# A change to a kernel

A Trainium2 kernel in Tile. Each change is traced through the code before it is run; then its result is given, and at the end why.

## The inputs

From the reference program:

~~~python
kernel_name = 'mk_conv_seq_d4_conv_nhwc64_106bd7'
~~~

The reference program's inputs, by name, type and shape:

~~~text
x: float32 [4, 64, 64, 64]
L0_conv_Wq: float32 [64, 64]
L0_conv_bq: float32 [64]
L0_conv_Wk: float32 [64, 64]
L0_conv_bk: float32 [64]
L0_conv_Wv: float32 [64, 64]
L0_conv_bv: float32 [64]
L0_conv_gamma: float32 [1]
L1_conv_ln1_g: float32 [64]
L1_conv_ln1_b: float32 [64]
L1_conv_pw1_w: float32 [64, 256]
L1_conv_pw1_b: float32 [256]
L1_conv_dw_w: float32 [3, 3, 1, 256]
L1_conv_dw_b: float32 [256]
L1_conv_sca_w: float32 [128, 128]
L1_conv_sca_b: float32 [128]
L1_conv_pw2_w: float32 [128, 64]
L1_conv_pw2_b: float32 [64]
L1_conv_beta: float32 [1, 1, 1, 64]
L1_conv_ln2_g: float32 [64]
L1_conv_ln2_b: float32 [64]
L1_conv_pw3_w: float32 [64, 256]
L1_conv_pw3_b: float32 [256]
L1_conv_pw4_w: float32 [128, 64]
L1_conv_pw4_b: float32 [64]
L1_conv_gamma: float32 [1, 1, 1, 64]
L3_conv_g_W: float32 [64, 32]
L3_conv_g_b: float32 [32]
L3_conv_phi_W: float32 [64, 32]
L3_conv_phi_b: float32 [32]
L3_conv_theta_W: float32 [64, 32]
L3_conv_theta_b: float32 [32]
L3_conv_w_W: float32 [32, 64]
L3_conv_w_b: float32 [64]
L3_conv_gamma: float32 [64]
L3_conv_beta: float32 [64]
~~~

## The kernel

This version passes the check below. Parts that the changes do not touch are left out, as marked.

~~~python
from contextlib import ExitStack
import concourse.bass as bass
import concourse.tile as tile
from concourse import mybir
from concourse.masks import make_identity
from concourse._compat import with_exitstack
F32 = mybir.dt.float32
AF = mybir.ActivationFunctionType
ALU = mybir.AluOpType
AX = mybir.AxisListType
PSUM = bass.MemoryType.PSUM
@with_exitstack
def general_path(ctx: ExitStack, tc: tile.TileContext, a: dict, out: bass.AP):
    nc = tc.nc
    B, H, W, C = a["x"].shape
    N = H * W
    assert (B, H, W, C) == (4, 64, 64, 64)
    EPS1, EPS3 = 1e-6, 1e-3
    const = ctx.enter_context(tc.tile_pool(name="const", bufs=1))
    keep = ctx.enter_context(tc.tile_pool(name="keep", bufs=1))
    big = ctx.enter_context(tc.tile_pool(name="big", bufs=3))
    xp = ctx.enter_context(tc.tile_pool(name="xp", bufs=3))
    wk = ctx.enter_context(tc.tile_pool(name="wk", bufs=8))
    vp = ctx.enter_context(tc.tile_pool(name="vp", bufs=1))
    sm = ctx.enter_context(tc.tile_pool(name="sm", bufs=3))
    pp = ctx.enter_context(tc.tile_pool(name="pp", bufs=2, space=PSUM))
    pa = ctx.enter_context(tc.tile_pool(name="pa", bufs=2, space=PSUM))
    def new_ps():
        return pp.tile([128, 1024], F32, tag="ps", name="ps")
    def new_acc():
        return pa.tile([128, 1024], F32, tag="acc", name="acc")
    def new_wk():
        return wk.tile([128, 1024], F32, tag="wk", name="wk")
    def new_big():
        return big.tile([128, 66 * 66], F32, tag="big", name="big")
    def new_x():
        return xp.tile([128, 32 * 65], F32, tag="x", name="x")[:, 0:2048]
    def new_xp():
        t = xp.tile([128, 32 * 65], F32, tag="x", name="x")
        return t.rearrange("p (w h) -> p w h", h=65)
# ... lines 41 to 43 left out
    xr = keep.tile([128, 2, N], F32, name="xr")
    wy = keep.tile([128, 2, W, C], F32, name="wy")
# ... lines 46 to 50 left out
    ident = const.tile([128, 128], F32, name="ident")
    make_identity(nc, ident)
    jmat = const.tile([128, 128], F32, name="jmat")
# ... lines 54 to 56 left out
    cmat = const.tile([128, 128], F32, name="cmat")
    nc.vector.tensor_sub(cmat, ident, jmat)
    bnmat = const.tile([128, 128], F32, name="bnmat")
    nc.gpsimd.memset(bnmat, 1.0 / (B * N))
    ones = const.tile([128, 64], F32, name="ones")
    nc.gpsimd.memset(ones, 1.0)
    eps1 = const.tile([128, 1], F32, name="eps1")
    nc.gpsimd.memset(eps1, EPS1)
    eps3 = const.tile([128, 1], F32, name="eps3")
# ... lines 66 to 74 left out
    for nm in names64 + names32 + names128:
# ... lines 76 to 81 left out
        col[nm] = n_rows
        n_rows += v.shape[0] // 128 if nm in names128 else 1
    rows = const.tile([n_rows, 128], F32, name="rows")
    nc.gpsimd.memset(rows, 0.0)
# ... lines 86 to 97 left out
    vec = const.tile([128, n_rows], F32, name="vec")
    ps = new_ps()
# ... lines 100 to 104 left out
    def V(nm, i=0, lo=0, hi=128):
        k = col[nm] + i
        return vec[lo:hi, k : k + 1]
    gam0 = const.tile([128, 1], F32, name="gam0")
# ... lines 109 to 111 left out
    def bcast_rows(nm):
        n = a[nm].shape[0]
        t = const.tile([128, n], F32, name="bc_" + nm)
        nc.gpsimd.dma_start(
            out=t, in_=a[nm].rearrange("(o n) -> o n", o=1).to_broadcast([128, n])
        )
        return t
# ... lines 119 to 123 left out
    def load2(nm):
        n = a[nm].shape[1]
        t = const.tile([128, n], F32, name="w_" + nm)
        for d in range(2):
            nc.gpsimd.dma_start(out=t[64 * d : 64 * d + 64, :], in_=a[nm])
        return t
# ... lines 130 to 133 left out
    def doubled(nm):
        n = a[nm].shape[1]
        t = const.tile([128, 2, 64], F32, name="d_" + nm)
        if n < 64:
            nc.gpsimd.memset(t, 0.0)
        for d in range(2):
            for e in range(2):
                nc.gpsimd.dma_start(out=t[64 * d : 64 * d + 64, e, 0:n], in_=a[nm])
        return t.rearrange("p e n -> p (e n)")
# ... lines 143 to 146 left out
    sca = const.tile([128, 128], F32, name="sca")
    nc.gpsimd.dma_start(out=sca, in_=a["L1_conv_sca_w"])
    pw2 = const.tile([128, C], F32, name="pw2")
    nc.gpsimd.dma_start(out=pw2, in_=a["L1_conv_pw2_w"])
    pw4 = const.tile([128, C], F32, name="pw4")
    nc.gpsimd.dma_start(out=pw4, in_=a["L1_conv_pw4_w"])
    www = const.tile([128, 65], F32, name="www")
# ... lines 154 to 157 left out
    diag = const.tile([128, 9, 128], F32, name="diag")
    for k in range(9):
        nc.vector.tensor_scalar_mul(diag[:, k, :], ident, V("L1_conv_dw_w", 2 * k))
    pwb = const.tile([128, 2, 2], F32, name="pwb")
# ... lines 162 to 164 left out
        ps = new_ps()
# ... lines 166 to 168 left out
    resb = const.tile([128, 2], F32, name="resb")
    nc.vector.tensor_mul(resb[:, 0:1], V("L1_conv_pw2_b"), V("L1_conv_beta"))
    nc.vector.tensor_mul(resb[:, 1:2], V("L1_conv_pw4_b"), V("L1_conv_gamma"))
    def load_x(bp):
        xs = [new_x(), new_x()]
        for g in range(4):
# ... lines 175 to 179 left out
            v = ps.rearrange("p (i b h) -> p i b h", i=8, b=2)
            for i, copy in enumerate((nc.vector.tensor_copy, nc.scalar.copy)):
                dst = xs[i][:, bass.ts(g, 512)].rearrange("p (i h) -> p i h", h=H)
                copy(dst, v[:, :, i, :])
        return xs
    def tok(x, s, j):
        if len(x.shape) == 3:
            return x[64 * s : 64 * s + 64, bass.ts(j, 8), 0:64]
        return x[64 * s : 64 * s + 64, bass.ts(j, 512)]
    def layer0(x):
# ... lines 190 to 198 left out
        v = vp.tile([128, 32, C], F32, tag="v", name="v")
        for s in range(2):
# ... lines 201 to 213 left out
            )
        acc = [new_acc(), new_acc()]
        before = None
        for t in range(33):
            now = None
            if t < 32:
                e = [new_wk() for _ in range(4)]
                nmx = sm.tile([128, 4], F32, tag="nmx", name="nmx")
                sums = sm.tile([128, 4], F32, tag="sums", name="sums")
                vq = sm.tile([128, 4, C], F32, tag="vq", name="vq")
                now = (t, e, vq)
            for g in range(4):
                if now:
                    ps = new_ps()
                    for r in range(2):
                        rows_ = slice(64 * r, 64 * r + 64)
                        mm(
                            ps[:, bass.ts(r, 512)],
                            q[rows_, bass.ts(t, 128)],
                            k[rows_, bass.ts(4 * r + g, 512)],
                            start=True,
                            stop=True,
# ... lines 236 to 238 left out
                if before:
                    tb, eb, vb = before
                    for r in range(2):
                        mm(
                            acc[g // 2][64 * r : 64 * r + 64, bass.ts(g % 2, 512)],
                            vb[:, g, :],
                            eb[g][:, bass.ts(r, 512)],
# ... lines 246 to 248 left out
            if now:
                nm = sm.tile([128, 1], F32, tag="nm", name="nm")
                nc.vector.tensor_reduce(nm, nmx, AX.X, ALU.min)
                wr = sm.tile([128, 4], F32, tag="wr", name="wr")
                act(wr, nmx, AF.Exp, bias=nm, scale=-1.0)
                tot = sm.tile([128, 1], F32, tag="tot", name="tot")
                prod = sm.tile([128, 4], F32, tag="prod", name="prod")
                stt(prod, sums, 1.0, wr, ALU.mult, ALU.mult, accum_out=tot)
                rec = sm.tile([128, 1], F32, tag="rec", name="rec")
                nc.vector.reciprocal(rec, tot)
                nc.vector.tensor_scalar_mul(wr, wr, rec)
                nc.vector.tensor_mul(
# ... lines 261 to 265 left out
        for i in range(2):
            xs = x[:, bass.ts(i, 1024)]
            stt(xs, acc[i], gam0, xs, ALU.mult, ALU.add)
    def norm(x, g):
        y = new_xp()
        for j in range(4):
# ... lines 272 to 277 left out
            act(t[:, 512:1024], ps[:, 512:1024], AF.Sqrt, bias=eps1)
            nc.vector.reciprocal(t[:, 0:512], t[:, 512:1024])
            stt(
                y[:, bass.ts(j, 8), 0:64],
# ... lines 282 to 288 left out
    def layer1(x):
# ... lines 290 to 316 left out
        ysum = sm.tile([128, 4], F32, tag="ysum", name="ysum")
        for j in range(4):
            w0 = 16 * j
            y2 = yg[:, w0 : w0 + 16, :]
            for k in range(9):
                win = pads[1][:, w0 + k % 3 : w0 + k % 3 + 16, k // 3 : k // 3 + 64]
                wt = V("L1_conv_dw_w", 2 * k + 1)
                if k == 0:
                    nc.vector.tensor_scalar(y2, win, wt, V("L1_conv_dw_b", 1), ALU.mult, ALU.add)
                else:
                    stt(y2, win, wt, y2, ALU.mult, ALU.add)
            ps = new_ps()
# ... lines 329 to 347 left out
        ytot = sm.tile([128, 1], F32, tag="ytot", name="ytot")
        nc.vector.tensor_reduce(ytot, ysum, AX.X, ALU.add)
        ps = new_ps()
        mm(ps[:, 0:1], sca, ytot, start=True, stop=True)
        ch = sm.tile([128, 1], F32, tag="ch", name="ch")
        nc.vector.tensor_scalar(ch, ps[:, 0:1], 1.0 / N, V("L1_conv_sca_b"), ALU.mult, ALU.add)
        pw2s = sm.tile([128, C], F32, tag="pw2s", name="pw2s")
# ... lines 355 to 397 left out
    def neg_max(nmr, lhs, rhs, chunks):
        mx = sm.tile([128, 8, 4], F32, tag="mx", name="mx")
# ... lines 400 to 405 left out
        nm = sm.tile([128, 8], F32, tag="nm8", name="nm8")
        nc.vector.tensor_reduce(nm, mx, AX.X, ALU.max, negate=True)
        ps = new_ps()
        nc.tensor.transpose(ps[0:8, 0:128], nm, ident)
        nc.vector.tensor_copy(nmr, ps[0:8, 0:128])
    def layer2(x, b):
        bp, p0 = b // 2, 64 * (b % 2)
        nc.gpsimd.memset(x[:, :, 64:65], 1.0)
        ko, qm = new_big(), new_big()
        nc.gpsimd.memset(ko[64:65, 0:N], 1.0)
        for g in range(4):
            ps = new_ps()
            for i in range(8):
                nc.tensor.transpose(ps[0:64, bass.ts(i, 128)], x[:, 8 * g + i, 0:64], ident)
            nc.vector.tensor_copy(ko[0:64, bass.ts(g, 1024)], ps[0:64, :])
            nc.scalar.copy(qm[0:64, bass.ts(g, 1024)], ps[0:64, :])
        def maxima(ib):
            nmr = sm.tile([8, 128], F32, tag="nmr", name="nmr")
            neg_max(
                nmr,
                lambda r, ic: ko[0:64, bass.ts(ic, 128)],
                lambda r, jc: ko[0:64, bass.ts(jc, 512)],
                range(8 * ib, 8 * ib + 8),
            )
            nc.sync.dma_start(
                out=qm[64:65, bass.ts(ib, 1024)].rearrange("o (t n) -> o t n", t=8), in_=nmr
            )
        maxima(0)
        for ib in range(4):
            if ib < 3:
                maxima(ib + 1)
            acc = new_acc()
            before = None
            for jc in range(33):
                now = None
                if jc < 32:
                    ps = new_ps()
                    for r in range(2):
                        mm(
                            ps[:, bass.ts(r, 512)],
                            ko[0:65, bass.ts(jc, 128)],
                            qm[0:65, bass.ts(2 * ib + r, 512)],
                            start=True,
# ... lines 449 to 453 left out
                if before:
                    jb, eb = before
                    for r in range(2):
                        mm(
                            acc[0:65, bass.ts(r, 512)],
                            x[:, jb, :],
                            eb[:, bass.ts(r, 512)],
                            start=jb == 0,
                            stop=jb == 31,
                        )
                before = now
            o = new_wk()
            nc.vector.tensor_copy(o[0:65, :], acc[0:65, :])
            ps = new_ps()
            for r in range(2):
# ... lines 469 to 475 left out
            rec = new_wk()
            nc.vector.reciprocal(rec[0:64, :], ps[0:64, :])
            nc.vector.tensor_mul(o[0:64, :], o[0:64, :], rec[0:64, :])
            cols = bass.ts(ib, 1024)
            nc.vector.tensor_add(xr[p0 : p0 + 64, bp, cols], o[0:64, :], ko[0:64, cols])
    def layer3(b):
        bp, p0 = b // 2, 64 * (b % 2)
        x = new_x()
        for g in range(2):
# ... lines 485 to 491 left out
            nc.vector.tensor_copy(x[:, 1024 * g : 1024 * g + 512], ps[:, 0:512])
            nc.scalar.copy(x[:, 1024 * g + 512 : 1024 * g + 1024], ps[:, 512:1024])
        th, ph = new_big(), new_big()
        for s in range(2):
            for j in range(4):
# ... lines 497 to 500 left out
                nc.vector.tensor_scalar_add(th[:, cols], ps[:, 0:512], V("L3_conv_theta_b"))
                act(ph[:, cols], ps[:, 512:1024], AF.Identity, bias=V("L3_conv_phi_b"))
        gx = vp.tile([128, 32, 33], F32, tag="gx", name="gx")
        nc.gpsimd.memset(gx[:, :, 32:33], 1.0)
# ... lines 505 to 519 left out
        def maxima(nb):
            nmr = sm.tile([8, 128], F32, tag="nmr", name="nmr")
            neg_max(
                nmr,
                lambda r, ic: th[64 * r : 64 * r + 32, bass.ts(ic, 128)],
                lambda r, jc: ph[64 * r : 64 * r + 32, bass.ts(jc, 512)],
                range(8 * nb, 8 * nb + 8),
            )
# ... lines 528 to 534 left out
        for nb in range(4):
            if nb < 3:
                maxima(nb + 1)
            acc = new_acc()
            before = None
            for mc in range(33):
                now = None
                if mc < 32:
                    ps = new_ps()
                    for r in range(2):
                        rows_ = slice(64 * r, 64 * r + 33)
                        mm(
                            ps[:, bass.ts(r, 512)],
                            ph[rows_, bass.ts(mc, 128)],
                            th[rows_, bass.ts(2 * nb + r, 512)],
                            start=True,
                            stop=True,
# ... lines 552 to 555 left out
                if before:
                    mb, eb = before
                    for r in range(2):
                        mm(
                            acc[64 * r : 64 * r + 33, bass.ts(r, 512)],
                            gx[:, mb, :],
                            eb[:, bass.ts(r, 512)],
# ... lines 563 to 567 left out
            for r in range(2):
                rows_ = slice(64 * r, 64 * r + 33)
                nc.vector.tensor_copy(y[rows_, 0:512], acc[rows_, bass.ts(r, 512)])
            for r in range(2):
                rows_ = slice(64 * r, 64 * r + 33)
                ps = new_ps()
                pv = ps[p0 : p0 + 64, :].rearrange("p (i n) -> p i n", n=128)
                for i in range(8):
                    mm(pv[:, i, 0:65], y[rows_, bass.ts(i, 64)], www[rows_, :], start=True, stop=True)
                rec = sm.tile([128, 8], F32, tag="rec8", name="rec8")[p0 : p0 + 64, :]
                nc.vector.reciprocal(rec, pv[:, :, 64])
                w0 = 2 * (16 * (nb % 2) + 8 * r) + nb // 2
                dst = wy[p0 : p0 + 64, bp, w0 : w0 + 15 : 2, :]
# ... lines 581 to 592 left out
    def channel_mean(src):
        ps = new_ps()
        for bp in range(2):
            part = sm.tile([128, C], F32, tag="part", name="part")
            nc.vector.tensor_reduce(part, src(bp).rearrange("p w c -> p c w"), AX.X, ALU.add)
            mm(ps[:, 0:C], bnmat, part, start=bp == 0, stop=bp == 1)
        return ps[:, 0:C]
    mean = const.tile([128, C], F32, name="mean")
    nc.vector.tensor_copy(mean, channel_mean(lambda bp: wy[:, bp]))
    def squares(bp):
        nc.vector.tensor_sub(wy[:, bp], wy[:, bp], mean.unsqueeze(1).to_broadcast([128, W, C]))
        t = new_big()[:, 0:N].rearrange("p (w c) -> p w c", c=C)
        act(t, wy[:, bp], AF.Square)
        return t
    scale = const.tile([128, C], F32, name="scale")
    act(scale, channel_mean(squares), AF.Sqrt, bias=eps3)
    nc.vector.reciprocal(scale, scale)
    nc.vector.tensor_mul(scale, scale, gam3)
    for bp in range(2):
# ... lines 612 to 621 left out
LO, HI = 1e-26, 1e26
@with_exitstack
def fast_path(ctx: ExitStack, tc: tile.TileContext, a: dict, out: bass.AP, bad):
    nc = tc.nc
    B, H, W, C = a["x"].shape
    N = H * W
    assert (B, H, W, C) == (4, 64, 64, 64)
    EPS1, EPS3 = 1e-6, 1e-3
    const = ctx.enter_context(tc.tile_pool(name="const", bufs=1))
    keep = ctx.enter_context(tc.tile_pool(name="keep", bufs=1))
    big = ctx.enter_context(tc.tile_pool(name="big", bufs=5))
    ep = ctx.enter_context(tc.tile_pool(name="ep", bufs=6))
    tp = ctx.enter_context(tc.tile_pool(name="tp", bufs=2))
    xn = ctx.enter_context(tc.tile_pool(name="xn", bufs=1))
    sm = ctx.enter_context(tc.tile_pool(name="sm", bufs=2))
    pp = ctx.enter_context(tc.tile_pool(name="pp", bufs=3, space=PSUM))
    pa = ctx.enter_context(tc.tile_pool(name="pa", bufs=2, space=PSUM))
    PW = 65
    def new_ps(name="ps"):
        return pp.tile([128, 1024], F32, tag="ps", name=name)
    def new_acc(name="acc"):
        return pa.tile([128, 512], F32, tag="acc", name=name)
    def new_e(name="e"):
        return ep.tile([128, 2048], F32, tag="e", name=name)
    def new_t(name="t"):
        return tp.tile([128, 1024], F32, tag="t", name=name)
    def new_big(name):
        return big.tile([128, 4096], F32, tag="big", name=name)
    def new_pad(name="pad"):
        return big.tile([128, 66 * PW + 2], F32, tag="pad", name=name, bufs=1)
# ... lines 652 to 654 left out
    X = keep.tile([128, B, 2048], F32, name="X")
# ... lines 656 to 668 left out
    ident = const.tile([128, 128], F32, name="ident")
    make_identity(nc, ident)
    cmat = const.tile([128, 128], F32, name="cmat")
# ... lines 672 to 678 left out
    jsel = const.tile([128, 32], F32, name="jsel")
    nc.vector.tensor_scalar_mul(jsel, sel[:, 0:32], 1.0 / C)
    bsel = const.tile([128, 128], F32, name="bsel")
    ps = new_ps()
    nc.tensor.transpose(ps[:, 0:128], sel, ident)
    nc.vector.tensor_copy(bsel, ps[:, 0:128])
    eps1 = const.tile([128, 1], F32, name="eps1")
    nc.gpsimd.memset(eps1, EPS1)
    eps3 = const.tile([128, 1], F32, name="eps3")
    nc.gpsimd.memset(eps3, EPS3)
    ones = const.tile([128, 64], F32, name="ones")
    nc.gpsimd.memset(ones, 1.0)
    def blocks(nm, weight, n_out, places, width):
        t = const.tile([128, width], F32, name=nm)
        nc.gpsimd.memset(t, 0.0)
        for s, o in places:
            nc.gpsimd.dma_start(out=t[64 * s : 64 * s + 64, o : o + n_out], in_=a[weight])
        return t
# ... lines 697 to 708 left out
    for nm in names64 + names32 + names128:
# ... lines 710 to 713 left out
        col[nm] = n_rows
        n_rows += v.shape[0] // 128 if nm in names128 else 1
    rows = new_t("rows")[0:n_rows, 0:128]
    for nm in names128:
# ... lines 718 to 727 left out
    vec = const.tile([128, n_rows], F32, name="vec")
    ps = new_ps()
    nc.tensor.transpose(ps[:, :n_rows], rows, ident[:n_rows, :n_rows])
    nc.vector.tensor_copy(vec, ps[:, :n_rows])
    def V(nm, i=0, lo=0, hi=128):
        k = col[nm] + i
        return vec[lo:hi, k : k + 1]
    gam0 = const.tile([128, 1], F32, name="gam0")
# ... lines 736 to 738 left out
    def bcast_rows(nm):
        n = a[nm].shape[0]
        t = const.tile([128, n], F32, name="bc_" + nm)
        nc.gpsimd.dma_start(
            out=t, in_=a[nm].rearrange("(o n) -> o n", o=1).to_broadcast([128, n])
        )
        return t
# ... lines 746 to 748 left out
    sca = const.tile([128, 128], F32, name="sca")
    nc.gpsimd.dma_start(out=sca, in_=a["L1_conv_sca_w"])
    pw2 = const.tile([128, C], F32, name="pw2")
    nc.gpsimd.dma_start(out=pw2, in_=a["L1_conv_pw2_w"])
    pw3 = blocks("pw3", "L1_conv_pw3_w", 256, [(0, 0), (1, 0)], 256)
    pw4 = const.tile([128, C], F32, name="pw4")
# ... lines 755 to 762 left out
    for jj in range(2):
        t = const.tile([128, 128], F32, name=f"wo{jj}")
# ... lines 765 to 769 left out
    pwb = const.tile([128, 2, 2], F32, name="pwb")
# ... lines 771 to 773 left out
        ps = new_ps()
# ... lines 775 to 777 left out
    resb = const.tile([128, 2], F32, name="resb")
    nc.vector.tensor_mul(resb[:, 0:1], V("L1_conv_pw2_b"), V("L1_conv_beta"))
    nc.vector.tensor_mul(resb[:, 1:2], V("L1_conv_pw4_b"), V("L1_conv_gamma"))
    sums0 = const.tile([128, B, 32], F32, name="sums0")
    sums2 = const.tile([128, B, 32], F32, name="sums2")
    ext3 = const.tile([128, B, 2, 2], F32, name="ext3")
    bst = const.tile([128, B, 2, 2, 6], F32, name="bst")
    def load_x(b):
        for g in range(2):
            ps = new_ps()
            for i in range(8):
                nc.tensor.transpose(ps[:, bass.ts(i, 128)], rows_x[b][:, 8 * g + i, :], ident)
            (nc.vector.tensor_copy if g else nc.scalar.copy)(X[:, b, bass.ts(g, 1024)], ps)
            yield 3.0
    def tok(x, s, j):
        return x[64 * s : 64 * s + 64, bass.ts(j, 512)]
    items, due = [], {}
    def at(i, fn):
        due.setdefault(i, []).append(fn)
    class Lane:
        def __init__(self):
            self.now, self.next, self.gens = 0.0, 0.0, []
        def add(self, *gens):
            if not self.gens:
                self.next = self.now
            self.gens += gens
        def step(self):
            try:
                self.next = max(self.next, self.now - 8.0) + next(self.gens[0])
            except StopIteration:
                self.gens.pop(0)
        def tick(self, us):
            self.now += us
            while self.gens and self.next <= self.now:
                self.step()
        def drain(self):
            while self.gens:
                self.step()
# ... lines 816 to 854 left out
    def layer0(b):
        x, m, first = X[:, b], im[b], len(items)
        tiles = {}
        def scores(t):
            es = [new_e() for _ in range(2)]
            zs = sm.tile([128, 4], F32, tag="zs", name="zs", bufs=4)
            vq = sm.tile([128, C], F32, tag="vq", name="vq", bufs=4)
            for g in range(4):
                ps = new_ps()
                for r in range(2):
                    rows_ = slice(64 * r, 64 * r + 64)
                    mm(
                        ps[:, bass.ts(r, 512)], m.q[rows_, bass.ts(t, 128)],
                        m.k[rows_, bass.ts(g, 512)], start=True, stop=True,
                    )
                act(
                    es[g // 2][:, bass.ts(g % 2, 1024)], ps, AF.Exp, bias=SHIFT0,
                    accum_out=zs[:, g : g + 1],
                )
            tiles[t] = es, vq, zs
        def scale(t):
            es, vq, zs = tiles[t]
            tot = sums0[:, b, t : t + 1]
            nc.vector.tensor_reduce(tot, zs, AX.X, ALU.add)
            rec = sm.tile([128, 1], F32, tag="rec", name="rec")
            nc.vector.reciprocal(rec, tot)
            nc.vector.tensor_scalar_mul(vq, m.v[:, t, :], rec)
        def products(p, half):
            accs = [new_acc() for _ in range(2)]
            for t in (2 * p, 2 * p + 1):
                es, vq, _ = tiles[t]
                for g in range(2):
                    for r in range(2):
                        mm(
                            accs[g][64 * r : 64 * r + 64, :], vq,
                            es[half][:, 1024 * g + 512 * r : 1024 * g + 512 * r + 512],
                            start=t == 2 * p, stop=t == 2 * p + 1,
                        )
            for g in range(2):
                xs = x[:, bass.ts(2 * half + g, 512)]
                stt(xs, accs[g], gam0, xs, ALU.mult, ALU.add)
        for t in range(32):
            items.append((lambda t=t: scores(t), 3.6))
        for p in range(16):
            for half in range(2):
                at(first + 2 * p + 2 + half, lambda p=p, half=half: products(p, half))
        for t in range(32):
            at(first + t, lambda t=t: scale(t))
    def norm(x, g, y):
        var = None
# ... lines 905 to 910 left out
            nc.vector.tensor_copy(y[:, bass.ts(jp, 1024)], ps)
            yield 7.0
            if var is None:
                var = new_ps("var")
            for i in range(2):
                p = 32 * (2 * jp + i)
                mm(var[p : p + 32, 0:512], jsel, t[:, bass.ts(i, 512)], start=True, stop=True)
        t = new_t()
        act(t[:, 0:512], var[:, 0:512], AF.Sqrt, bias=eps1)
        nc.vector.reciprocal(t[:, 512:1024], t[:, 0:512])
        yield 10.0
        for jp in range(2):
            ps = new_ps()
            for i in range(2):
                p = 32 * (2 * jp + i)
                mm(
                    ps[:, bass.ts(i, 512)], bsel[p : p + 32, :], t[p : p + 32, 512:1024],
                    start=True, stop=True,
                )
            ys = y[:, bass.ts(jp, 1024)]
            stt(ys, ps, g, ys, ALU.mult, ALU.mult)
            yield 3.5
    def layer1(b):
        x = X[:, b]
        y = xn.tile([128, 2048], F32, tag="xn", name="xn")
        yield from norm(x, V("L1_conv_ln1_g"), y)
        yg = new_big("yg")[:, 0:N].rearrange("p (w h) -> p w h", h=H)
        ysum = sm.tile([128, 4], F32, tag="ysum", name="ysum")
        for r in (1, 0):
            pad = new_pad()
            nc.gpsimd.memset(pad[:, 0:PW], 0.0)
            nc.gpsimd.memset(pad[:, 65 * PW : 66 * PW + 2], 0.0)
            nc.gpsimd.memset(
                pad[:, PW : 65 * PW].rearrange("p (w h) -> p w h", h=PW)[:, :, 0:1], 0.0
            )
            inner = pad[:, PW + 1 : 65 * PW + 1].rearrange("p (q s h) -> p q s h", s=2, h=PW)
            for j in range(4):
                ps = new_ps()
                for s in range(2):
                    mm(
                        ps[:, bass.ts(s, 512)], pw1[64 * s : 64 * s + 64, bass.ts(r, 128)],
                        tok(y, s, j), start=True, stop=True,
                    )
                for s in range(2):
                    act(
                        inner[:, bass.ts(j, 8), s, 0:H],
                        ps[:, bass.ts(s, 512)].rearrange("p (q h) -> p q h", h=H),
                        AF.Identity, bias=pwb[:, 0, r : r + 1],
                    )
                yield 3.5
            for j in range(4):
                w0 = 16 * j
                y2 = yg[:, w0 : w0 + 16, :]
                out_ = y2 if r else new_t("y1").rearrange("p (w h) -> p w h", h=H)
                for k in range(9):
                    o = (w0 + k % 3) * PW + k // 3
                    win = pad[:, o : o + 16 * PW].rearrange("p (w h) -> p w h", h=PW)[:, :, 0:H]
                    wt = V("L1_conv_dw_w", 2 * k + r)
                    if k == 0:
                        nc.vector.tensor_scalar(out_, win, wt, V("L1_conv_dw_b", r), ALU.mult, ALU.add)
                    else:
                        stt(out_, win, wt, out_, ALU.mult, ALU.add)
                    yield 1.8
                if not r:
                    stt(y2, out_, 1.0, y2, ALU.mult, ALU.mult, accum_out=ysum[:, j : j + 1])
                    yield 1.8
        ytot = sm.tile([128, 1], F32, tag="ytot", name="ytot")
        nc.vector.tensor_reduce(ytot, ysum, AX.X, ALU.add)
        yield 3.5
        ps = new_ps()
        mm(ps[:, 0:1], sca, ytot, start=True, stop=True)
        ch = sm.tile([128, 1], F32, tag="ch", name="ch")
        nc.vector.tensor_scalar(ch, ps[:, 0:1], 1.0 / N, V("L1_conv_sca_b"), ALU.mult, ALU.add)
        pw2s = sm.tile([128, C], F32, tag="pw2s", name="pw2s")
        nc.vector.tensor_scalar_mul(pw2s, pw2, ch)
        yield 3.5
        for j in range(4):
            ps = new_ps()
            for s in range(2):
                w0 = 16 * j + s
                mm(
                    ps[64 * s : 64 * s + 64, 0:512], pw2s, yg[:, w0 : w0 + 15 : 2, :],
                    start=True, stop=True,
                )
            t = new_t()
            act(t[:, 0:512], ps[:, 0:512], AF.Identity, bias=resb[:, 0:1], scale=V("L1_conv_beta"))
            xs = x[:, bass.ts(j, 512)]
            nc.vector.tensor_add(xs, xs, t[:, 0:512])
            yield 3.5
        z = xn.tile([128, 2048], F32, tag="xn", name="xn")
        yield from norm(x, V("L1_conv_ln2_g"), z)
        for j in range(4):
            t, u = new_t(), new_t("u")
            for s in range(2):
                ps = new_ps()
                for r in range(2):
                    mm(
                        ps[:, bass.ts(r, 512)], pw3[64 * s : 64 * s + 64, bass.ts(r, 128)],
                        tok(z, s, j), start=True, stop=True,
                    )
                cols = bass.ts(s, 512)
                act(t[:, cols], ps[:, 0:512], AF.Identity, bias=pwb[:, 1, 0:1])
                stt(u[:, cols], ps[:, 512:1024], pwb[:, 1, 1:2], t[:, cols], ALU.add, ALU.mult)
                yield 3.5
            ps = new_ps()
            for s in range(2):
                mm(ps[64 * s : 64 * s + 64, 0:512], pw4, u[:, bass.ts(s, 512)], start=True, stop=True)
            act(t[:, 0:512], ps[:, 0:512], AF.Identity, bias=resb[:, 1:2], scale=V("L1_conv_gamma"))
            xs = x[:, bass.ts(j, 512)]
            nc.vector.tensor_add(xs, xs, t[:, 0:512])
            yield 3.5
    def features2(b):
        x = X[:, b]
        im[b].ko = ko = new_big("ko")
        kv = ko[:, 0:N].rearrange("p (a e n) -> p a e n", e=2, n=128)
        for g in range(2):
            ps = new_ps()
            for i in range(8):
                nc.tensor.transpose(ps[:, bass.ts(i, 128)], x[:, bass.ts(8 * g + i, 128)], ident)
            for e in range(2):
                src = ps[64 * e : 64 * e + 64, :].rearrange("p (a n) -> p a n", n=128)
                for d, copy in enumerate((nc.vector.tensor_copy, nc.scalar.copy)):
                    copy(kv[64 * d : 64 * d + 64, bass.ts(g, 8), e, :], src)
            yield 7.0
    def layer2(b):
        x, m, first = X[:, b], im[b], len(items)
        xw = x.rearrange("p (w h) -> p w h", h=H)
        m.ph = None
        m.zs = sm.tile([128, 32, 4], F32, tag="zs2", name="zs2")
        es, acc = {}, {}
        def scores(n):
            ib = n // 8
            for jb in range(4 * (n % 8), 4 * (n % 8) + 4):
                ps = new_ps()
                for r in range(2):
                    rows_ = slice(64 * r, 64 * r + 64)
                    mm(
                        ps[:, bass.ts(r, 512)], m.ko[rows_, bass.ts(jb, 128)],
                        m.ko[rows_, bass.ts(2 * ib + r, 512)], start=True, stop=True,
                    )
                if jb % 2 == 0:
                    e = new_e()
                es[n, jb] = e[:, bass.ts(jb % 2, 1024)]
                act(es[n, jb], ps, AF.Exp, bias=SHIFT2, accum_out=m.zs[:, jb, ib : ib + 1])
        def products(n):
            ib = n // 8
            if n % 8 == 0:
                acc[0] = new_acc()
            for jb in range(4 * (n % 8), 4 * (n % 8) + 4):
                for r in range(2):
                    mm(
                        acc[0][64 * r : 64 * r + 64, :], xw[:, jb, :], es[n, jb][:, bass.ts(r, 512)],
                        start=jb == 0, stop=jb == 31,
                    )
            if n % 8 == 7:
                if m.ph is None:
                    m.ph = new_big("ph")
                nc.vector.tensor_copy(m.ph[:, 2048:2560], acc[0])
        def turn(ib):
            ps = new_ps()
            for i in range(4):
                nc.tensor.transpose(
                    ps[:, bass.ts(i, 128)], m.ph[:, 2048 + 128 * i : 2176 + 128 * i], ident
                )
            nc.vector.tensor_copy(
                m.ph[:, bass.ts(ib, 512)].rearrange("p (r q h) -> p q r h", r=2, q=4),
                ps[:, 0:512].rearrange("p (q r h) -> p q r h", q=4, r=2),
            )
        for n in range(32):
            items.append((lambda n=n: scores(n), 4.6))
            at(first + n + 1, lambda n=n: products(n))
            if n % 8 == 7:
                at(first + n + 2, lambda n=n: turn(n // 8))
    def close2(b):
        x, m = X[:, b], im[b]
        nc.vector.tensor_reduce(sums2[:, b, :], m.zs, AX.X, ALU.add)
        rz = sm.tile([128, 32], F32, tag="rz2", name="rz2")
        nc.vector.reciprocal(rz, sums2[:, b, :])
        for i in range(4):
            d = m.ph[:, bass.ts(i, 512)].rearrange("p (w h) -> p w h", h=H)
            nc.vector.tensor_mul(d, d, rz[:, bass.ts(i, 8)].unsqueeze(2).to_broadcast([128, 8, H]))
            xs = x[:, bass.ts(i, 512)]
            nc.vector.tensor_add(xs, xs, m.ph[:, bass.ts(i, 512)])
            yield 2.0
    wys = {}
    def open3(b):
        x, m = X[:, b], im[b]
        m.tg = new_big("tg")
        m.th = m.tg[:, 0:1024]
        m.gx = m.tg[:, 1024:2048].rearrange("p (t d) -> p t d", d=32)
        ps = new_ps()
        for nb in range(2):
            for jj in range(2):
                mm(
                    ps[:, bass.ts(nb, 512)], thw[jj], x[:, bass.ts(2 * nb + jj, 512)],
                    start=jj == 0, stop=jj == 1,
                )
        nc.vector.tensor_scalar_add(m.th, ps, V("L3_conv_theta_b"))
        yield 3.5
        for j in range(4):
            ps = new_ps()
            for s in range(2):
                mm(
                    ps[:, bass.ts(s, 512)], phw[64 * s : 64 * s + 64, :], tok(x, s, j),
                    start=True, stop=True,
                )
            nc.vector.tensor_scalar_add(
                m.ph[:, 0:N].rearrange("p (s n) -> p s n", s=2)[:, :, bass.ts(j, 512)],
                ps.rearrange("p (s n) -> p s n", s=2), V("L3_conv_phi_b"),
            )
            yield 3.5
        ps = new_ps()
        for t in range(16):
            mm(ps[:, bass.ts(t, 64)], x[:, bass.ts(t, 128)], gw, start=True, stop=True)
        for s in range(2):
            nc.vector.tensor_add(
                m.gx[:, bass.ts(s, 16), :],
                ps.rearrange("p (t s d) -> p t s d", s=2, d=32)[:, :, s, :],
                gb.unsqueeze(1).to_broadcast([128, 16, 32]),
            )
        yield 3.5
    def layer3(b):
        m, first = im[b], len(items)
        es, st = {}, {}
        def scores(n):
            nb, mc = n // 32, n % 32
            e = es[n] = new_e()
            tiles = [new_ps(), new_ps()]
            for k in range(4):
                rows_ = slice(32 * k, 32 * k + 32)
                mm(
                    tiles[k // 2][:, bass.ts(k % 2, 512)], m.ph[rows_, bass.ts(mc, 128)],
                    m.th[rows_, bass.ts(nb, 512)], start=True, stop=True,
                )
            for kp in range(2):
                act(e[:, bass.ts(kp, 1024)], tiles[kp], AF.Exp)
        def products(n):
            nb, mc = n // 32, n % 32
            e, esum = es[n], m.tg[:, 2048:4096]
            if mc == 0:
                st["y"] = new_acc()
            for k in range(4):
                mm(
                    st["y"][32 * k : 32 * k + 32, :], m.gx[:, mc, :], e[:, bass.ts(k, 512)],
                    start=mc == 0, stop=mc == 31,
                )
            if mc % 10 == 9:
                if mc == 9:
                    st["z"] = new_acc("accz")
                for k in range(4):
                    mm(
                        st["z"][32 * k : 32 * k + 32, :], ones[:, 0:32], e[:, bass.ts(k, 512)],
                        start=mc == 9, stop=False,
                    )
            elif mc == 1:
                nc.vector.tensor_add(esum, es[n - 1], e)
            elif mc:
                nc.vector.tensor_add(esum, esum, e)
            if mc == 31:
                st["yz"] = new_t("yz")
                nc.scalar.copy(st["yz"][:, 0:512], st["y"])
        def totals():
            z, yz = st["z"], st["yz"]
            for k in range(4):
                mm(
                    z[32 * k : 32 * k + 32, :], ones[:, 0:32], m.tg[:, 2048 + 512 * k : 2560 + 512 * k],
                    start=False, stop=True,
                )
            nc.vector.reciprocal(yz[:, 512:1024], z)
            nc.vector.tensor_mul(yz[:, 0:512], yz[:, 0:512], yz[:, 512:1024])
        def close(nb):
            yz = st["yz"]
            if b % 2 == 0 and nb == 0:
                wys["pair"] = new_big("wy") if b else new_pad("wy")
            if nb == 0:
                wys[b] = wys["pair"][:, bass.ts(b % 2, 2048)]
            ps = new_ps()
            for jj in range(2):
                mm(ps[:, bass.ts(jj, 512)], wo[jj], yz[:, 0:512], start=True, stop=True)
            wy = wys[b][:, bass.ts(nb, 1024)]
            act(wy, ps, AF.Identity, bias=V("L3_conv_w_b"))
            for i in range(2):
                nc.vector.bn_stats(bst[:, b, nb, i, :], wy[:, bass.ts(i, 512)])
            for i, op in enumerate((ALU.max, ALU.min)):
                nc.vector.tensor_reduce(ext3[:, b, nb, i : i + 1], yz[:, 512:1024], AX.X, op)
        for n in range(64):
            items.append((lambda n=n: scores(n), 1.0))
            at(first + n + 2, lambda n=n: products(n))
            if n % 32 == 31:
                at(first + n + 4, totals)
                at(first + n + 8, lambda n=n: close(n // 32))
    conv_from, misc_from, misc_to = {}, {}, {}
    for b in range(B):
        if b:
            misc_to[len(items)] = True
        layer0(b)
        if b + 1 < B:
            gens = [load_x(i) for i in range(1, B)] if b == 0 else []
            misc_from[32 * b + 2 if b == 0 else 32 * b + 16] = gens + [project0(b + 1)]
        conv_from[32 * b + 34] = layer1(b)
    misc_from[112] = [features2(0)]
    for b in range(B):
        misc_to[len(items)] = True
        f = len(items)
        layer2(b)
        more = [features2(b + 1)] if b + 1 < B else []
        if b == 0:
            misc_from[f + 16] = more
        else:
            misc_from[f + 3] = [close2(b - 1), open3(b - 1)]
            misc_from[f + 22] = more
            misc_to[len(items)] = True
            layer3(b - 1)
    f = len(items)
    misc_from[f - 56] = [close2(B - 1), open3(B - 1)]
    misc_to[f] = True
    layer3(B - 1)
    for gen in (load_x(0), project0(0)):
        for _ in gen:
            pass
    def run():
        for i in range(max(max(due) + 1, len(items))):
            if i in misc_to:
                misc.drain()
            if i in misc_from:
                misc.add(*misc_from[i])
            if i in conv_from:
                conv.add(conv_from[i])
            us = 1.0
            if i < len(items):
                fn, us = items[i]
                fn()
            for lane in (conv, misc):
                lane.tick(us)
            for fn in due.get(i, []):
                fn()
            for lane in (conv, misc):
                lane.tick(us)
    with tc.manual_schedule(engines={mybir.EngineType.PE, mybir.EngineType.Activation, mybir.EngineType.DVE}):
        run()
    half = new_t("half")[:, 0:128]
    for i in range(2):
        nc.vector.tensor_scalar_mul(half[:, 64 * i : 64 * i + 64], ident[:, 0:64], 0.5)
    for i in range(2):
        cols = slice(64 * i, 64 * i + 64)
        stt(half[:, cols], ident[:, 64:128], 0.5, half[:, cols], ALU.mult, ALU.add)
    mv = sm.tile([128, 2], F32, tag="mv", name="mv")
    nc.vector.bn_aggr(mv, bst.rearrange("p b n i s -> p (b n i s)"))
    ps = new_ps()
    mm(ps[:, 0:1], half, mv[:, 0:1], start=True, stop=True)
    mean = sm.tile([128, 1], F32, tag="mean", name="mean")
    nc.vector.tensor_copy(mean, ps[:, 0:1])
    dm = sm.tile([128, 1], F32, tag="dm", name="dm")
    nc.vector.tensor_sub(dm, mv[:, 0:1], mean)
    nc.vector.tensor_mul(dm, dm, dm)
    nc.vector.tensor_add(dm, dm, mv[:, 1:2])
    mm(ps[:, 512:513], half, dm, start=True, stop=True)
    scale = sm.tile([128, 1], F32, tag="scale", name="scale")
    act(scale, ps[:, 512:513], AF.Sqrt, bias=eps3)
    nc.vector.reciprocal(scale, scale)
    nc.vector.tensor_mul(scale, scale, V("L3_conv_gamma"))
    shift = sm.tile([128, 1], F32, tag="shift", name="shift")
    nc.vector.tensor_mul(shift, scale, mean)
    nc.vector.tensor_sub(shift, V("L3_conv_beta"), shift)
    for b in range(B):
        dst = out[b].rearrange(by_rows, p=2, w=2)
        for g in range(2):
            cols = bass.ts(g, 1024)
            xs, ws = X[:, b, cols], wys[b][:, cols]
            act(ws, ws, AF.Identity, bias=shift, scale=scale)
            nc.vector.tensor_add(xs, xs, ws)
            ps = new_ps()
            for i in range(8):
                nc.tensor.transpose(
                    ps[:, bass.ts(i, 128)], X[:, b, bass.ts(8 * g + i, 128)], ident
                )
            o = new_e("o")[:, 0:1024]
            nc.vector.tensor_copy(o[:, 0:512], ps[:, 0:512])
            nc.scalar.copy(o[:, 512:1024], ps[:, 512:1024])
            for p in range(2):
                nc.sync.dma_start(
                    out=dst[p, :, bass.ts(g, 8)],
                    in_=o[64 * p : 64 * p + 64, :].rearrange("p (q n) -> p q n", n=128),
                )
    n0 = 2 * B * 32
    vals = [
        (sums0.rearrange("p b t -> p (b t)"), LO, HI),
        (sums2.rearrange("p b t -> p (b t)"), LO, HI),
        (ext3.rearrange("p b n i -> p (b n i)"), 1.0 / HI, 1.0 / LO),
    ]
    good = sm.tile([128, 3], F32, tag="good", name="good")
    total = 0
    for i, (v, lo, hi) in enumerate(vals):
        n = v.shape[1]
        total += 128 * n
        t = new_t("inside")
        nc.vector.tensor_scalar(t[:, 0:n], v, lo, None, ALU.is_ge)
        stt(t[:, 0:n], v, hi, t[:, 0:n], ALU.is_le, ALU.mult, accum_out=good[:, i : i + 1])
    ps = new_ps()
    mm(ps[0:1, 0:3], ones[:, 0:1], good, start=True, stop=True)
    cnt = sm.tile([1, 1], F32, tag="cnt", name="cnt")
    nc.vector.tensor_reduce(cnt, ps[0:1, 0:3], AX.X, ALU.add)
    nc.vector.tensor_scalar(bad, cnt, -1.0, float(total), ALU.mult, ALU.add)
@with_exitstack
def conv_seq_kernel(ctx: ExitStack, tc: tile.TileContext, a: dict, out: bass.AP):
    nc = tc.nc
    flag = ctx.enter_context(tc.tile_pool(name="flag", bufs=1))
    bad = flag.tile([1, 1], mybir.dt.int32, name="bad")
    fast_path(tc, a, out, bad)
    n_bad = nc.values_load(bad[0:1, 0:1], min_val=0, max_val=1 << 20)
    with tc.If(n_bad > 0):
        general_path(tc, a, out)
_INS = [
    "x", "L0_conv_Wq", "L0_conv_bq", "L0_conv_Wk", "L0_conv_bk", "L0_conv_Wv", "L0_conv_bv", "L0_conv_gamma",
    "L1_conv_ln1_g", "L1_conv_ln1_b", "L1_conv_pw1_w", "L1_conv_pw1_b", "L1_conv_dw_w", "L1_conv_dw_b",
    "L1_conv_sca_w", "L1_conv_sca_b", "L1_conv_pw2_w", "L1_conv_pw2_b", "L1_conv_beta", "L1_conv_ln2_g",
    "L1_conv_ln2_b", "L1_conv_pw3_w", "L1_conv_pw3_b", "L1_conv_pw4_w", "L1_conv_pw4_b", "L1_conv_gamma",
    "L3_conv_g_W", "L3_conv_g_b", "L3_conv_phi_W", "L3_conv_phi_b", "L3_conv_theta_W", "L3_conv_theta_b",
    "L3_conv_w_W", "L3_conv_w_b", "L3_conv_gamma", "L3_conv_beta",
]
_OUTS = [((4, 64, 64, 64), "float32")]
def kernel(**inputs):
# ... lines 1333 to 1339 left out
    for name in _INS:
        v = _np.ascontiguousarray(inputs[name])
        arrays[f"in_{name}_dram"] = v
        args[name] = nc.dram_tensor(
            f"in_{name}_dram", v.shape, _mybir.dt.from_np(v.dtype), kind="ExternalInput"
        ).ap()
    outs = [
        nc.dram_tensor(f"out_{i}_dram", shape, _mybir.dt.from_np(_np.dtype(dtype)), kind="ExternalOutput").ap()
# ... lines 1348 to 1354 left out
~~~

## The check

Each version is built for the chip and then run in the instruction-level simulator with its race detector on. The run must end, and the outputs must be finite and agree with the reference within bounds. A version can fail by a data race, a semaphore race, a deadlock, NaN or inf, wrong values, a read of memory that it has not written, or a refusal by the build. The simulator fills memory that was never written with NaN and refuses most reads of bytes that still belong to an earlier tile. Tile gives a tile its slot at its first write; tiles of one tag take their slots in the order in which the code first writes them, while other ready work may be reordered; a deadlock over slots is found when the kernel is built.

## Change 1, to the kernel above

~~~diff
--- before.py
+++ after.py
@@ -1038,14 +1038,16 @@
         m.ph = None
         m.zs = sm.tile([128, 32, 4], F32, tag="zs2", name="zs2")
         es, acc = {}, {}
+        quads = ((0, 0), (1, 0), (0, 1), (1, 1))
         def scores(n):
             ib = n // 8
             for jb in range(4 * (n % 8), 4 * (n % 8) + 4):
                 ps = new_ps()
-                for r in range(2):
+                for r, c in quads:
                     rows_ = slice(64 * r, 64 * r + 64)
                     mm(
-                        ps[:, bass.ts(r, 512)], m.ko[rows_, bass.ts(jb, 128)],
+                        ps[64 * c : 64 * c + 64, bass.ts(r, 512)],
+                        m.ko[rows_, 128 * jb + 64 * c : 128 * jb + 64 * c + 64],
                         m.ko[rows_, bass.ts(2 * ib + r, 512)], start=True, stop=True,
                     )
                 if jb % 2 == 0:
@@ -1055,17 +1057,19 @@
         def products(n):
             ib = n // 8
             if n % 8 == 0:
-                acc[0] = new_acc()
+                acc[0], acc[1] = new_acc(), new_acc()
             for jb in range(4 * (n % 8), 4 * (n % 8) + 4):
-                for r in range(2):
+                for r, c in quads:
+                    rows_ = slice(64 * r, 64 * r + 64)
                     mm(
-                        acc[0][64 * r : 64 * r + 64, :], xw[:, jb, :], es[n, jb][:, bass.ts(r, 512)],
-                        start=jb == 0, stop=jb == 31,
+                        acc[r][64 * c : 64 * c + 64, :], xw[rows_, jb, :],
+                        es[n, jb][rows_, bass.ts(c, 512)], start=jb == 0, stop=jb == 31,
                     )
             if n % 8 == 7:
                 if m.ph is None:
                     m.ph = new_big("ph")
-                nc.vector.tensor_copy(m.ph[:, 2048:2560], acc[0])
+                nc.scalar.copy(m.ph[:, 2048:2560], acc[0])
+                nc.vector.tensor_add(m.ph[:, 2048:2560], m.ph[:, 2048:2560], acc[1])
         def turn(ib):
             ps = new_ps()
             for i in range(4):
~~~

### Trace

1. The diff, hunk by hunk.
- Layer2 setup: adds `quads = ((0, 0), (1, 0), (0, 1), (1, 1))`, read as (r, c).
- `scores(n)`: the two K=64, M=128 matmuls per `jb` become four K=64, M=64 matmuls. They touch `ps` (pool `pp`, tag `ps`, 2 banks) and the `m.ko` column slices `128*jb+64*c`.
- `products(n)`, allocation: one `new_acc()` becomes two (pool `pa`, tag `acc`, `bufs=2`, one bank each).
- `products(n)`, matmuls: the K=128 matmul into `acc[0][64*r...]` becomes a K=64 matmul into `acc[r][64*c...]`, with `xw[rows_, jb, :]` and `es[n, jb][rows_, bass.ts(c, 512)]`.
- Evacuation: a VectorE copy becomes `nc.scalar.copy` of `acc[0]` plus a VectorE `tensor_add` of `acc[1]` into `m.ph[:, 2048:2560]`.

2. `scores`, coverage. Take jb=0, ib=0. (0,0) writes ps[0:64, 0:512] from ko rows 0:64, columns 0:64. (1,0) writes ps[0:64, 512:1024] from rows 64:128. (0,1) writes ps[64:128, 0:512] from columns 64:128, and (1,1) writes the last quarter. At jb=31, c=1 the slice is 4032:4096, inside 4096. `features2` writes both 64-partition halves with the same data (`for d, copy in enumerate(...)`), so either row half gives the same product. The four quarters fill what `act(es[n, jb], ps, AF.Exp, ...)` reads.

3. `scores`, PSUM. Do two row tiles write one bank? The Trainium skill's PSUM page warns that different row tiles may not write one bank at the same time, while column tiles may. Here r picks both the row tile and the bank: `bass.ts(r, 512)` is 2 KiB, exactly one bank. Row tile 0 only writes the first bank, row tile 1 only the second. The c=0 and c=1 writes use quadrants 0-1 and 2-3, so each `start=True` clears only its own bits. No collision and no lost bits.

4. `products`, arithmetic. acc[0][64c:64c+64] sums over the first 64 key positions of each block and acc[1] over the last 64, both for query half c. Their sum is the old K=128 product, laid out at 64c as the old code had it at 64r. `start=jb == 0` happens once per quarter, at n%8==0; `stop=jb == 31` at n%8==7. Row tile r goes only to `acc[r]`, a tile with its own bank. The values agree up to rounding order.

5. Operands. Both operands of each matmul start at the same partition, 0 or 64. xw is a view of `X`, whose rows are written before. The ScalarE copy reads fp32 PSUM and writes SBUF. The `tensor_add` has one PSUM input (`acc[1]`) and one SBUF input, so the one-PSUM-input rule holds. Its in-place fp32 read and write use the same elements. The ACT-to-DVE dependency through `m.ph` goes through tracked tiles. Nothing illegal.

6. Slots within layer2. `pp` takes 3 x 2 = 6 banks and `pa` 2 x 1 = 2, so all 8 are in use and `pa` has exactly two slots. At n=0 both are taken. At n=7 both are read by the copy and the add. At n=8, `products(8)` is issued at first+9, after `products(7)` at first+8 with its evacuation. Both readers precede the new writes in program order, so this closes.

7. Slots from layer0(3) into layer2(0). The last layer0 products (p=15, half=1) are at first+2*15+2+1 = first+33. Layer0 has 32 items, so this is index f+1, with f the start of layer2(0). `products(0)` of layer2 is registered for f+1 too, but later, so it runs second in `due`. The layer0 call ends with `stt(xs, accs[g], ...)` on both tiles. They are released by earlier work. Closes.

8. Slots from layer2(1) into layer3(0). Layer2 `products(31)` is at first+32, the first index of layer3. Layer3 `products(0)` is at its first+2. Closes in the same way.

9. Slots from layer3(0) into layer2(2). Loop b=1 issues `layer2(1)` then `layer3(0)`; loop b=2 issues `layer2(2)`. Let f be the first index of layer2(2); layer3(0) has 64 items, so its first is f-64.
- `at(first + n + 2, ... products(n))`, n=63: index f+1.
- `at(first + n + 4, totals)`, n=63: index f-64+67 = f+3.
- Layer2(2) `at(first + n + 1, ... products(n))`, n=0: index f+1, appended after layer3's entry.

Which `acc` tiles are live at f+1? For nb=1, `st["y"]` was made at mc=0 and `st["z"] = new_acc("accz")` at mc=9, on the same tag `acc`. In `products(63)` y is read by `nc.scalar.copy(st["yz"][:, 0:512], st["y"])`, so y can be released. z is not finished: `totals` still adds to it with `start=False, stop=True` and reads it in `nc.vector.reciprocal(yz[:, 512:1024], z)`, both at f+3.

10. Is one slot enough there? The old code made one tile in layer2 `products(0)`, which fitted y's slot while z lived. The new code makes two. quads (0,0) first writes `acc[0]`, taking y's slot. quads (1,0) first writes `acc[1]`, needing the other slot, which z holds until the reciprocal at f+3. That reciprocal needs the `totals` matmuls on TensorE, issued after these products.

11. Could TensorE run the `totals` matmuls first? The whole run is inside `with tc.manual_schedule(engines={mybir.EngineType.PE, mybir.EngineType.Activation, mybir.EngineType.DVE})`, which names PE and so fixes its stream to code order. The matmul into `acc[1]` stands at the head of PE at f+1; the `totals` matmuls stand behind it. The one waits for z's release, the release waits for `totals`, and `totals` waits behind the one. That is a cycle over slots.

12. Is the case different inside layer3? At first+34 `products(32)` takes one new y while z of nb=0 lives until first+35, and y of nb=0 was read at first+33. Two slots suffice there. The same cycle as in step 10 recurs from layer3(1) into layer2(3).

13. Weighing. The quadrant mapping, bank separation and sum of the two accumulators hold. The overlap of layer3's z tile with layer2's two accumulators needs three `acc` slots where there are two, on every schedule that keeps PE in code order. It is met when the kernel is built, before any value can be compared. The forecast is a deadlock over the `acc` slots at the start of layer2(2).

Verdict before the run: it deadlocks (chance of passing: 4 in 100).

### Result

The version deadlocked.

~~~text
DeadlockException: Deadlock detected!
Tile acc_10166 (needed by I-10168, InstMatmult from kernel.py::1064) is waiting for a slot of tag 'acc' (without tag= or offset=, a tile's tag is its name) of pool 'pa' (bufs=2); all of that tag's slots are held by acc_10165, accz_9810.
If the tiles on a line above must be live at the same time, raise bufs= for their tag or give some of them another tag.
  line 1354, in kernel: with _tile.TileContext(nc) as tc:
~~~

## Trying a fix

Steps 9 to 11 found it. `acc_10166` is layer2's `acc[1]`; `acc_10165` (`acc[0]`) and `accz_9810` (layer3's `z`) hold both slots of `pa`. `totals`, which frees `z`, must precede layer2's products in code; moving it keeps two accumulators without another bank.

~~~diff
--- before.py
+++ after.py
@@ -1202,5 +1202,5 @@
             at(first + n + 2, lambda n=n: products(n))
             if n % 32 == 31:
-                at(first + n + 4, totals)
+                at(first + n + 2, totals)
                 at(first + n + 8, lambda n=n: close(n // 32))
     conv_from, misc_from, misc_to = {}, {}, {}
~~~

For n=63 `totals` now lands at f+1, after `products(63)` and before layer2's `products(0)`, because `due` keeps registration order. Its reciprocal frees `z`, and the copy has freed y, so both `acc` slots open. The last `esum` add and `yz` copy still precede it; `close` stays later. No tile grows. The remaining risk is a second fault that the deadlock hid, perhaps in the row-tile matmuls. Chance of passing: 90 in 100.

The patched version passed the check.

The run confirms that freeing `z` before layer2's two accumulators closes every wait over `acc`; it compared outputs too, though the patched version was not run on a chip. The patch cures the fault and keeps the change. "must precede" holds only while both accumulators come from `pa`. All eight `totals` calls move, where two needed it, giving up two items between `products` and `totals` each time but the last; n=63 of the first two batches would suffice.

## Why change 1 failed

A slot of a tag is free only after the last use of its tile. Where `manual_schedule` keeps PE in code order and a new tile needs that slot for its first write by a matmul, that last use must neither be nor depend on a matmul that stands behind this first write. This follows from Tile's slot rule and the fixed order. Before the change, layer2 opened one accumulator at that index, so y's freed slot was enough while z lived.

On a chip. The build stops while the instructions are being ordered, so no program exists and nothing reaches a chip.

The trace in hindsight. The forecast was right. Step 9 decided it, by placing `products(63)` and the first `products` of `layer2(2)` both at f+1 and `totals` at f+3. Steps 10 and 11 then drew the cycle. Step 11 inferred from its arguments that `manual_schedule` keeps PE in code order; the result is consistent with that. The recurrence from `layer3(1)` into `layer2(3)` in step 12 was not shown separately, since the build stopped earlier, though the moved `totals` covers it. The failure left the quadrant mapping and sums of steps 2 to 5 open; the patched version keeps those lines and passed the check.

To carry over. When a change makes a stage open two accumulators instead of one from a shared PSUM tag, list the tiles still live at that index from the preceding stage's late work, such as `totals` here, and count them with the new tiles against the tag's slots. Where there are too few slots, check that the last use of each tile whose slot is needed does not depend on work that stands behind the new tile's first write in an engine's fixed order.
